# A change to a kernel

A Trainium2 kernel in raw Bass. Each change is traced through the code before it is run; then its result is given, and at the end why.

## The inputs

The reference program's inputs, by name, type and shape:

~~~text
dense_ctx: float32 [512, 16]
ids: int32 [512, 39]
tbl_0: float32 [12500, 32]
tbl_1: float32 [12500, 32]
tbl_2: float32 [12500, 32]
tbl_3: float32 [1250, 32]
tbl_4: float32 [1000, 32]
tbl_5: float32 [125000, 32]
tbl_6: float32 [12500, 32]
tbl_7: float32 [125000, 32]
tbl_8: float32 [125000, 32]
tbl_9: float32 [12500, 32]
tbl_10: float32 [1000, 32]
tbl_11: float32 [12500, 32]
tbl_12: float32 [125000, 32]
tbl_13: float32 [1250, 32]
tbl_14: float32 [1250, 32]
tbl_15: float32 [1000, 32]
tbl_16: float32 [1250, 32]
tbl_17: float32 [125000, 32]
tbl_18: float32 [12500, 32]
tbl_19: float32 [12500, 32]
tbl_20: float32 [12500, 32]
tbl_21: float32 [12500, 32]
tbl_22: float32 [1250, 32]
tbl_23: float32 [1000, 32]
tbl_24: float32 [1000, 32]
tbl_25: float32 [12500, 32]
tbl_26: float32 [125000, 32]
tbl_27: float32 [1000, 32]
tbl_28: float32 [1250, 32]
tbl_29: float32 [1250, 32]
tbl_30: float32 [1000, 32]
tbl_31: float32 [12500, 32]
tbl_32: float32 [1250, 32]
tbl_33: float32 [1000, 32]
tbl_34: float32 [1250, 32]
tbl_35: float32 [1250, 32]
tbl_36: float32 [1000, 32]
tbl_37: float32 [1250, 32]
tbl_38: float32 [12500, 32]
W_top1: float32 [208, 512]
b_top1: float32 [512]
W_top2: float32 [512, 256]
b_top2: float32 [256]
W_top3: float32 [256, 1]
L0_rec_W1: float32 [1521, 128]
L0_rec_W2: float32 [2496, 128]
~~~

## The kernel

This version passes the check below.

~~~python
from contextlib import ExitStack
import numpy as np
import concourse.bass as bass
from concourse import mybir
F32 = mybir.dt.float32
BF16 = mybir.dt.bfloat16
I32 = mybir.dt.int32
U32 = mybir.dt.uint32
ALU = mybir.AluOpType
ACT = mybir.ActivationFunctionType
P = 128
B = 512
F = 39
D = 32
K1 = 128
J = K1 // 2
K2 = 128
DENSE = 16
GROUPS = B // P
PAIRS = 4
COLS = P * D // PAIRS
CH = COLS // 2
QUADS = COLS // P
QB = P // D
SHIFTS = F // 2 + 1
PER_TILE = P // F
TILES = -(-SHIFTS // PER_TILE)
ROWS = [F * min(PER_TILE, SHIFTS - PER_TILE * t) for t in range(TILES)]
X3 = 3 * F
PIECES = 3
FP = F // PIECES
M1, M2 = 512, 256
HX = J + F
NZ = 4
ROUNDS = [(0, 3), (3, 6), (6, 8)]
TB = 8
def field_choices():
    m = np.zeros((3, F, 1 + TILES, PER_TILE, F), np.float32)
    for i in range(F):
        for r in range(PER_TILE):
            m[:, i, 0, r, i] = 1
            for t in range(TILES):
                if PER_TILE * t + r < SHIFTS:
                    m[:, (i + PER_TILE * t + r) % F, 1 + t, r, i] = 1
    return m.reshape(X3, (1 + TILES) * X3)
def pair_rows(s):
    n = F - s
    runs = [((0, n, s), (0, n, F * s))]
    if s:
        runs.append(((n, s, (F + 1) * n + s - F), (n, s, (F + 1) * n + F * (s - F))))
    return runs
def dlrm_tower(nc, dense, ids, tables, w_top1, b_top1, w_top2, b_top2, w_top3, w1, w2,
               choices, ident, ident16, out):
    with ExitStack() as ctx:
        def sb(name, shape, dt=F32):
            return ctx.enter_context(nc.sbuf_tensor(name, shape, dt))
        def sem(name):
            return ctx.enter_context(nc.semaphore(name))
        slots = ctx.enter_context(nc.psum_tensor("slots", [P, 2, COLS], F32))
        ps_h = ctx.enter_context(nc.psum_tensor("ps_h", [P, CH], F32))
        ps_t = ctx.enter_context(nc.psum_tensor("ps_t", [P, CH], F32))
        ps_x = ctx.enter_context(nc.psum_tensor("ps_x", [P, CH], F32))
        ps_g = ctx.enter_context(nc.psum_tensor("ps_g", [P, CH], F32))
        ids_sb = sb("ids_sb", [P, GROUPS * F], I32)
        idx = sb("idx", [P, F], I32)
        emb = sb("emb", [P, F, D])
        rest = sb("rest", [P, F, D])
        parts = sb("parts", [P, D, X3], BF16)
        xt = sb("xt", [X3, 2 * P * D], BF16)
        choice = sb("choice", [X3, 1 + TILES, X3], BF16)
        id32 = sb("id32", [P, P])
        id16 = sb("id16", [P, P], BF16)
        w_pq = sb("w_pq", [X3, TILES, J])
        w_qp = sb("w_qp", [X3, TILES, J])
        w_pair = sb("w_pair", [X3, TILES, J])
        w_c2 = sb("w_c2", [J, F, K2])
        w_f1 = sb("w_f1", [HX, F, J])
        xa = sb("xa", [X3, 2, COLS])
        z = sb("z", [P, NZ, COLS])
        h_sb = sb("h_sb", [P, CH])
        hx = sb("hx", [P, 2, QUADS, HX])
        xdiag = sb("xdiag", [P, 2, QUADS, QB * F])
        gram = sb("gram", [HX, F, B])
        dense_sb = sb("dense_sb", [P, GROUPS, DENSE])
        w_t1a = sb("w_t1a", [J + DENSE, M1])
        w_t1b = sb("w_t1b", [K2, M1])
        w_t2 = sb("w_t2", [P, M1 // P, M2])
        w_t3 = sb("w_t3", [P, M2 // P])
        bias1 = sb("bias1", [P, M1 // P])
        bias2 = sb("bias2", [P, M2 // P])
        za = sb("za", [J + DENSE, B])
        y_sb = sb("y_sb", [1, B])
        conv2 = sb("conv2", [K2, B])
        top1 = z[:, 0:2, :].rearrange("p a (c b) -> p (a c) b", b=B)
        top2 = z[:, 2, :].rearrange("p (c b) -> p c b", b=B)
        ids_loaded = sem("ids_loaded")
        choice_loaded = sem("choice_loaded")
        ident_loaded = sem("ident_loaded")
        wpair_loaded = sem("wpair_loaded")
        wcin_loaded = sem("wcin_loaded")
        top_loaded = sem("top_loaded")
        out_stored = sem("out_stored")
        idx_ready = sem("idx_ready")
        idx_seen = sem("idx_seen")
        gathered = [sem(f"gathered{p}") for p in range(PIECES)]
        part1_made = sem("part1_made")
        rest_made = sem("rest_made")
        part2_made = sem("part2_made")
        part3_made = sem("part3_made")
        turned = sem("turned")
        turned_copied = sem("turned_copied")
        zero_done = sem("zero_done")
        wqp_zero = sem("wqp_zero")
        wpair_made = sem("wpair_made")
        a_chosen = sem("a_chosen")
        a_copied = sem("a_copied")
        b_chosen = sem("b_chosen")
        z_made = [sem("z_made0"), sem("z_made1")]
        h_summed = sem("h_summed")
        h_copied = sem("h_copied")
        h_turned = sem("h_turned")
        hx_copied = sem("hx_copied")
        x_turned = sem("x_turned")
        x_copied = sem("x_copied")
        gram_done = sem("gram_done")
        gram_copied = sem("gram_copied")
        dense_turned = sem("dense_turned")
        dense_copied = sem("dense_copied")
        cin_done = sem("cin_done")
        cin_copied = sem("cin_copied")
        top1_done = sem("top1_done")
        top1_act = sem("top1_act")
        top1_dve = sem("top1_dve")
        top2_done = sem("top2_done")
        top2_act = sem("top2_act")
        top2_dve = sem("top2_dve")
        y_done = sem("y_done")
        y_copied = sem("y_copied")
        SLOT = [0, 1, 0, 1, 0, 1, 1]
        RANK = [0, 0, 1, 1, 2, 2, 3]
        PER_SLOT = [3, 4]
        def z_count(k, t):
            return k * PER_SLOT[SLOT[t]] + (RANK[t] + 1)
        def xt_base(g):
            return (g % 2) * (P * D)
        block = ctx.enter_context(nc.Block())
        @block.sync
        def _(sp):
            sp.dma_start(ids_sb[:].rearrange("p (g f) -> p g f", g=GROUPS),
                         ids.rearrange("(g p) f -> p g f", p=P)).then_inc(ids_loaded, 16)
            sp.dma_start(choice[:], choices.rearrange("p (m r) -> p m r", r=X3)).then_inc(choice_loaded, 16)
            sp.dma_start(id16[:], ident16).then_inc(ident_loaded, 16)
            sp.dma_start(id32[:], ident).then_inc(ident_loaded, 16)
            for s in range(SHIFTS):
                t, r = s // PER_TILE, s % PER_TILE
                for run_pq, run_qp in pair_rows(s):
                    for dst, (i0, n, row) in ((w_pq, run_pq), (w_qp, run_qp)):
                        if dst is w_qp and s == 0:
                            continue
                        src = w1[row:row + (F + 1) * (n - 1) + 1:F + 1, 0:J]
                        sp.dma_start(dst[F * r + i0:F * r + i0 + n, t, :], src).then_inc(wpair_loaded, 16)
            sp.dma_start(w_c2[:], w2.rearrange("(i j) k -> j i k", j=J)).then_inc(wcin_loaded, 16)
            sp.dma_start(w_f1[J:HX, :, :], w1[:, J:K1].rearrange("(i p) k -> p i k", p=F)).then_inc(wcin_loaded, 16)
            sp.dma_start(dense_sb[:], dense.rearrange("(g p) c -> p g c", p=P)).then_inc(top_loaded, 16)
            sp.dma_start(w_t1a[0:J, :], w_top1[0:J, :]).then_inc(top_loaded, 16)
            sp.dma_start(w_t1a[J:J + DENSE, :], w_top1[J + K2:J + K2 + DENSE, :]).then_inc(top_loaded, 16)
            sp.dma_start(w_t1b[:], w_top1[J:J + K2, :]).then_inc(top_loaded, 16)
            sp.dma_start(w_t2[:], w_top2.rearrange("(c p) m -> p c m", p=P)).then_inc(top_loaded, 16)
            with nc.allow_non_contiguous_dma(reason="a few hundred biases and weights, one per partition"):
                sp.dma_start(w_t3[:], w_top3.rearrange("(c p) o -> p (c o)", p=P)).then_inc(top_loaded, 16)
                sp.dma_start(bias1[:], b_top1.rearrange("(c p) -> p c", p=P)).then_inc(top_loaded, 16)
                sp.dma_start(bias2[:], b_top2.rearrange("(c p) -> p c", p=P)).then_inc(top_loaded, 16)
            sp.wait_ge(y_copied, 1)
            sp.dma_start(out.rearrange("b o -> o b"), y_sb[:]).then_inc(out_stored, 16)
            sp.wait_ge(out_stored, 16)
        TOP_LOADS = 8
        WPAIR_LOADS = sum((1 if s == 0 else 2 * len(pair_rows(s))) for s in range(SHIFTS))
        @block.gpsimd
        def _(gp):
            def gather_group(g, first):
                for p in range(PIECES):
                    if not first:
                        gp.wait_ge(rest_made, PIECES * g + (p + 1 - PIECES))
                    gp.tensor_copy(idx[:, p * FP:(p + 1) * FP],
                                   ids_sb[:, bass.ds(g * F + p * FP, FP)]).then_inc(idx_ready, 1)
                    gp.wait_ge(idx_ready, PIECES * g + (p + 1))
                    gp.sem_inc(idx_seen, 1)
                    for f in range(p * FP, (p + 1) * FP):
                        gp.indirect_dma_start(
                            out=emb[:, f, :], out_offset=None, in_=tables[f],
                            in_offset=bass.IndirectOffsetOnAxis(ap=idx[:, f:f + 1].bitcast(U32), axis=0),
                        ).then_inc(gathered[p], 16)
            gp.wait_ge(ids_loaded, 16)
            gather_group(0, True)
            with gp.Fori(1, GROUPS) as g:
                gather_group(g, False)
        @block.tensor
        def _(pe):
            def turn_batch(g, n):
                bank = (ps_t, ps_x)[n % 2][0:X3, :].bitcast(BF16)
                for e in range(TB):
                    mm = pe.transpose(bank[:, e * P:(e + 1) * P], parts[:, n * TB + e, :], id16[:, :])
                mm.then_inc(turned, 1)
            def choose(k, g, j, which, slot, signal):
                rows = X3 if which == 0 else ROWS[which - 1]
                for c in range(2):
                    mm = pe.matmul(slots[0:rows, slot, c * CH:(c + 1) * CH], choice[:, which, 0:rows],
                                   xt[:, bass.ds(xt_base(g) + (j * COLS + c * CH), CH)], start=True, stop=True)
                mm.then_inc(signal, 1)
            def choose_a(k, g, j):
                choose(k, g, j, 0, 0, a_chosen)
            def choose_b(k, g, j, t, first=False):
                if t == 0:
                    pe.wait_ge(a_copied, k + 1)
                elif t == 1:
                    if not first:
                        pe.wait_ge(z_made[1], PER_SLOT[1] * k)
                else:
                    before = t - 2 if t < 6 else 5
                    pe.wait_ge(z_made[SLOT[t]], z_count(k, before))
                choose(k, g, j, 1 + t, SLOT[t], b_chosen)
            def sum_tile(k, j, t, first):
                if t == 0 and not first:
                    pe.wait_ge(h_copied, k)
                pe.wait_ge(z_made[SLOT[t]], z_count(k, t))
                for c in range(2):
                    mm = pe.matmul(ps_h[c * J:(c + 1) * J, :], w_pair[0:ROWS[t], t, :],
                                   z[0:ROWS[t], (TILES * j + t) % NZ, c * CH:(c + 1) * CH],
                                   start=(t == 0), stop=(t == TILES - 1))
                if t == TILES - 1:
                    mm.then_inc(h_summed, 1)
            def turn_h(kp):
                pe.wait_ge(h_copied, kp + 1)
                pe.wait_ge(hx_copied, kp + 1)
                for q in range(CH // P):
                    mm = pe.transpose(ps_t[:, q * P:(q + 1) * P], h_sb[:, q * P:(q + 1) * P], id32[:, :])
                mm.then_inc(h_turned, 1)
            def turn_x(k, g, j, first):
                if not first:
                    pe.wait_ge(x_copied, k)
                for q in range(QUADS):
                    mm = pe.matmul(ps_x[:, q * F:(q + 1) * F],
                                   xt[:, bass.ds(xt_base(g) + (j * COLS + q * P), P)],
                                   choice[:, 0, 0:F], start=True, stop=True)
                mm.then_inc(x_turned, 1)
            def gram_round(kp, par, r):
                if r == 0:
                    pe.wait_ge(hx_copied, kp + 2)
                    pe.wait_ge(x_copied, kp + 1)
                pe.wait_ge(gram_copied, len(ROUNDS) * kp + r + 1)
                q0, q1 = ROUNDS[r]
                for q in range(q0, q1):
                    mm = pe.matmul(ps_g[0:HX, (q - q0) * QB * F:(q - q0 + 1) * QB * F], hx[:, par, q, :],
                                   xdiag[:, par, q, :], start=True, stop=True)
                mm.then_inc(gram_done, 1)
            def chunk_pair(g, j, first=False, last=False):
                k = g * PAIRS + j
                turns = j == PAIRS - 1 and not last
                gn, jn = (g + 1, 0) if j == PAIRS - 1 else (g, j + 1)
                for t in range(TILES):
                    sum_tile(k, j, t, first)
                    if t + 2 < TILES - 1:
                        choose_b(k, g, j, t + 2)
                    if t == 4 and not last:
                        if turns:
                            pe.wait_ge(turned_copied, (D // TB) * (g + 2))
                        pe.wait_ge(z_made[0], z_count(k, 4))
                        choose_a(k + 1, gn, jn)
                    if t == 5:
                        choose_b(k, g, j, 6)
                    if t == 6 and not last:
                        choose_b(k + 1, gn, jn, 0)
                        choose_b(k + 1, gn, jn, 1)
                    if t == 0 and not first:
                        turn_h(k - 1)
                    if t == 1:
                        turn_x(k, g, j, first)
                    if turns and t == 2:
                        pe.wait_ge(part3_made, PIECES * (g + 2))
                        if not first:
                            pe.wait_ge(hx_copied, k + 1)
                        turn_batch(g + 1, 0)
                        pe.wait_ge(x_copied, k + 1)
                        turn_batch(g + 1, 1)
                    if turns and t == 3:
                        for n in range(2, D // TB):
                            pe.wait_ge(turned_copied, (D // TB) * (g + 1) + (n - 1))
                            turn_batch(g + 1, n)
                    if 3 <= t < 3 + len(ROUNDS) and not first:
                        gram_round(k - 1, (j - 1) % 2, t - 3)
            pe.wait_ge(ident_loaded, 32)
            pe.wait_ge(top_loaded, 16 * TOP_LOADS)
            for g in range(GROUPS):
                mm = pe.transpose(ps_h[0:DENSE, g * P:(g + 1) * P], dense_sb[:, g, :], id32[:, :])
            mm.then_inc(dense_turned, 1)
            pe.wait_ge(part3_made, PIECES)
            for n in range(D // TB):
                if n >= 2:
                    pe.wait_ge(turned_copied, n - 1)
                turn_batch(0, n)
            pe.wait_ge(choice_loaded, 16)
            pe.wait_ge(turned_copied, D // TB)
            choose_a(0, 0, 0)
            choose_b(0, 0, 0, 0)
            choose_b(0, 0, 0, 1, first=True)
            pe.wait_ge(wpair_made, 1)
            pe.wait_ge(dense_copied, 1)
            chunk_pair(0, 0, first=True)
            with pe.Fori(0, GROUPS - 1) as g:
                for j in range(1, PAIRS):
                    chunk_pair(g, j)
                chunk_pair(g + 1, 0)
            for j in range(1, PAIRS):
                chunk_pair(GROUPS - 1, j, last=(j == PAIRS - 1))
            kl = GROUPS * PAIRS - 1
            turn_h(kl)
            for r in range(len(ROUNDS)):
                gram_round(kl, kl % 2, r)
            pe.wait_ge(gram_copied, len(ROUNDS) * (kl + 1) + 1)
            pe.wait_ge(wcin_loaded, 32)
            for i in range(F):
                pe.matmul(slots[:, 0, 0:B], w_c2[:, i, :], gram[0:J, i, :], start=(i == 0), stop=(i == F - 1))
                mm = pe.matmul(slots[0:J, 0, B:2 * B], w_f1[J:HX, i, :], gram[J:HX, i, :],
                               start=(i == 0), stop=(i == F - 1))
            mm.then_inc(cin_done, 1)
            pe.wait_ge(cin_copied, 2)
            top1_banks = [slots[:, 1, 0:B], slots[:, 1, B:2 * B], ps_h[:, :], ps_t[:, :]]
            for m in range(M1 // P):
                pe.matmul(top1_banks[m], w_t1a[:, m * P:(m + 1) * P], za[:, :], start=True, stop=False)
                pe.matmul(top1_banks[m], w_t1b[:, m * P:(m + 1) * P], conv2[:, :],
                          start=False, stop=True).then_inc(top1_done, 1)
            top2_banks = [ps_x[:, :], ps_g[:, :]]
            for c in range(M1 // P):
                if c % 2 == 0:
                    pe.wait_ge(top1_act, c // 2 + 1)
                else:
                    pe.wait_ge(top1_dve, c // 2 + 1)
                for m in range(M2 // P):
                    mm = pe.matmul(top2_banks[m], w_t2[:, c, m * P:(m + 1) * P], top1[:, c, :],
                                   start=(c == 0), stop=(c == M1 // P - 1))
                    if c == M1 // P - 1:
                        mm.then_inc(top2_done, 1)
            pe.wait_ge(top2_act, 1)
            pe.matmul(slots[0:1, 0, 0:B], w_t3[:, 0:1], top2[:, 0, :], start=True, stop=False)
            pe.wait_ge(top2_dve, 1)
            pe.matmul(slots[0:1, 0, 0:B], w_t3[:, 1:2], top2[:, 1, :], start=False, stop=True).then_inc(y_done, 1)
        @block.scalar
        def _(act):
            def part1(g, p):
                act.wait_ge(gathered[p], 16 * FP * (g + 1))
                fs = slice(p * FP, (p + 1) * FP)
                act.copy(parts[:, :, p * FP:(p + 1) * FP].rearrange("p d f -> p f d"),
                         emb[:, fs, :]).then_inc(part1_made, 1)
            def part2(g, p):
                act.wait_ge(rest_made, PIECES * g + (p + 1))
                act.copy(parts[:, :, F + p * FP:F + (p + 1) * FP].rearrange("p d f -> p f d"),
                         rest[:, p * FP:(p + 1) * FP, :]).then_inc(part2_made, 1)
            def copy_turned(g, n):
                act.wait_ge(turned, (D // TB) * g + (n + 1))
                bank = (ps_t, ps_x)[n % 2][0:X3, :].bitcast(BF16)
                dst = xt[:, bass.ds(xt_base(g), P * D)].rearrange("p (b d) -> p d b", d=D)
                act.copy(dst[:, n * TB:(n + 1) * TB, :],
                         bank.rearrange("p (e b) -> p e b", e=TB)).then_inc(turned_copied, 1)
            def copy_a(k, j):
                act.wait_ge(a_chosen, k + 1)
                act.copy(xa[:, j % 2, :], slots[0:X3, 0, :]).then_inc(a_copied, 1)
            def copy_h(kp):
                act.wait_ge(h_summed, kp + 1)
                act.copy(h_sb[:, :], ps_h[:, :]).then_inc(h_copied, 1)
            def copy_hx(kp, par):
                act.wait_ge(h_turned, kp + 1)
                act.copy(hx[:, par, :, 0:J].rearrange("p (c q) m -> p q c m", c=2),
                         ps_t[:, :].rearrange("p (q c m) -> p q c m", c=2, m=J)).then_inc(hx_copied, 1)
            def copy_x(k, par):
                act.wait_ge(x_turned, k + 1)
                src = ps_x[:, 0:QUADS * F].rearrange("p (q f) -> p q f", f=F)
                act.copy(hx[:, par, :, J:HX], src)
                for y in range(QB):
                    rows = slice(y * D, (y + 1) * D)
                    op = act.copy(xdiag[rows, par, :, y * F:(y + 1) * F], src[rows])
                op.then_inc(x_copied, 1)
            def copy_gram(gp_, jp, r):
                kp = gp_ * PAIRS + jp
                act.wait_ge(gram_done, len(ROUNDS) * kp + (r + 1))
                q0, q1 = ROUNDS[r]
                n = (q1 - q0) * QB
                b0 = gp_ * P + (jp * (P // PAIRS) + q0 * QB)
                act.copy(gram[:, :, bass.ds(b0, n)].rearrange("p i b -> p b i"),
                         ps_g[0:HX, 0:n * F].rearrange("p (b i) -> p b i", i=F)).then_inc(gram_copied, 1)
            def chunk_pair(g, j, first=False, last=False):
                k = g * PAIRS + j
                gp_, jp = (g, j - 1) if j else (g - 1, PAIRS - 1)
                splits = j >= 1 and not (isinstance(g, int) and g == GROUPS - 1)
                if not first:
                    copy_h(k - 1)
                    copy_hx(k - 1, jp % 2)
                if splits:
                    part1(g + 1, j - 1)
                copy_x(k, j % 2)
                if splits:
                    part2(g + 1, j - 1)
                if splits and j == PAIRS - 1:
                    for n in range(D // TB):
                        copy_turned(g + 1, n)
                if not first:
                    copy_gram(gp_, jp, 0)
                if not last:
                    copy_a(k + 1, j + 1)
                if not first:
                    copy_gram(gp_, jp, 1)
                    copy_gram(gp_, jp, 2)
            act.sem_inc(hx_copied, 1)
            act.sem_inc(gram_copied, 1)
            act.wait_ge(top_loaded, 16 * TOP_LOADS)
            act.wait_ge(dense_turned, 1)
            act.copy(za[J:J + DENSE, :], ps_h[0:DENSE, :]).then_inc(dense_copied, 1)
            for p in range(PIECES):
                part1(0, p)
                part2(0, p)
            for n in range(D // TB):
                copy_turned(0, n)
            copy_a(0, 0)
            act.wait_ge(zero_done, 1)
            chunk_pair(0, 0, first=True)
            with act.Fori(0, GROUPS - 1) as g:
                for j in range(1, PAIRS):
                    chunk_pair(g, j)
                chunk_pair(g + 1, 0)
            for j in range(1, PAIRS):
                chunk_pair(GROUPS - 1, j, last=(j == PAIRS - 1))
            kl = GROUPS * PAIRS - 1
            copy_h(kl)
            copy_hx(kl, kl % 2)
            for r in range(len(ROUNDS)):
                copy_gram(GROUPS - 1, PAIRS - 1, r)
            act.wait_ge(cin_done, 1)
            act.copy(conv2[:, :], slots[:, 0, 0:B]).then_inc(cin_copied, 1)
            top1_banks = [slots[:, 1, 0:B], slots[:, 1, B:2 * B], ps_h[:, :], ps_t[:, :]]
            for m in range(0, M1 // P, 2):
                act.wait_ge(top1_done, m + 1)
                act.activation(top1[:, m, :], top1_banks[m], ACT.Relu, bias=bias1[:, m:m + 1]).then_inc(top1_act, 1)
            act.wait_ge(top2_done, 1)
            act.activation(top2[:, 0, :], ps_x[:, :], ACT.Relu, bias=bias2[:, 0:1]).then_inc(top2_act, 1)
        @block.vector
        def _(dv):
            def make_rest(g, p):
                dv.wait_ge(part1_made, PIECES * g + (p + 1))
                fs = slice(p * FP, (p + 1) * FP)
                dv.tensor_tensor(rest[:, fs, :], emb[:, fs, :],
                                 parts[:, :, p * FP:(p + 1) * FP].rearrange("p d f -> p f d"),
                                 ALU.subtract).then_inc(rest_made, 1)
            def part3(g, p):
                dv.wait_ge(part2_made, PIECES * g + (p + 1))
                dv.tensor_tensor(parts[:, :, 2 * F + p * FP:2 * F + (p + 1) * FP].rearrange("p d f -> p f d"),
                                 rest[:, p * FP:(p + 1) * FP, :],
                                 parts[:, :, F + p * FP:F + (p + 1) * FP].rearrange("p d f -> p f d"),
                                 ALU.subtract).then_inc(part3_made, 1)
            def make_z(k, j, t):
                if t == 0:
                    dv.wait_ge(a_copied, k + 1)
                dv.wait_ge(b_chosen, TILES * k + (t + 1))
                n = ROWS[t]
                dv.tensor_tensor(z[0:n, (TILES * j + t) % NZ, :], xa[0:n, j % 2, :], slots[0:n, SLOT[t], :],
                                 ALU.mult).then_inc(z_made[SLOT[t]], 1)
            def chunk_pair(g, j):
                k = g * PAIRS + j
                splits = j >= 1 and not (isinstance(g, int) and g == GROUPS - 1)
                for t in range(TILES):
                    make_z(k, j, t)
                    if splits and t == 1:
                        make_rest(g + 1, j - 1)
                    if splits and t == 2:
                        part3(g + 1, j - 1)
            dv.memset(w_qp[0:F, 0, :], 0.0)
            dv.memset(xdiag[:, :, :, :], 0.0).then_inc(zero_done, 1)
            for p in range(PIECES):
                make_rest(0, p)
                part3(0, p)
            dv.wait_ge(wpair_loaded, 16 * WPAIR_LOADS)
            dv.tensor_tensor(w_pair[:, 0:TILES - 1, :], w_pq[:, 0:TILES - 1, :], w_qp[:, 0:TILES - 1, :], ALU.add)
            dv.tensor_tensor(w_pair[0:ROWS[-1], TILES - 1, :], w_pq[0:ROWS[-1], TILES - 1, :],
                             w_qp[0:ROWS[-1], TILES - 1, :], ALU.add).then_inc(wpair_made, 1)
            chunk_pair(0, 0)
            with dv.Fori(0, GROUPS - 1) as g:
                for j in range(1, PAIRS):
                    chunk_pair(g, j)
                chunk_pair(g + 1, 0)
            for j in range(1, PAIRS):
                chunk_pair(GROUPS - 1, j)
            dv.wait_ge(cin_done, 1)
            dv.tensor_copy(za[0:J, :], slots[0:J, 0, B:2 * B]).then_inc(cin_copied, 1)
            top1_banks = [slots[:, 1, 0:B], slots[:, 1, B:2 * B], ps_h[:, :], ps_t[:, :]]
            for m in range(1, M1 // P, 2):
                dv.wait_ge(top1_done, m + 1)
                dv.tensor_scalar(top1[:, m, :], top1_banks[m], bias1[:, m:m + 1], 0.0, ALU.add,
                                 ALU.max).then_inc(top1_dve, 1)
            dv.wait_ge(top2_done, 2)
            dv.tensor_scalar(top2[:, 1, :], ps_g[:, :], bias2[:, 1:2], 0.0, ALU.add, ALU.max).then_inc(top2_dve, 1)
            dv.wait_ge(y_done, 1)
            dv.tensor_copy(y_sb[:, :], slots[0:1, 0, 0:B]).then_inc(y_copied, 1)
TABLES = [f"tbl_{f}" for f in range(F)]
OTHERS = ["dense_ctx", "ids", "W_top1", "b_top1", "W_top2", "b_top2", "W_top3", "L0_rec_W1", "L0_rec_W2"]
def kernel(**inputs):
    import ml_dtypes
    import concourse.bacc as bacc
    from concourse.bass_utils import run_bass_kernel_spmd
    nc = bacc.Bacc("TRN2", target_bir_lowering=False, num_devices=1)
    arrays, ap = {}, {}
    def give(name, a):
        arrays[name] = a
        ap[name] = nc.dram_tensor(name, a.shape, mybir.dt.from_np(a.dtype), kind="ExternalInput").ap()
    for name in TABLES + OTHERS:
        give(name, np.ascontiguousarray(inputs[name]))
    give("choices", field_choices().astype(ml_dtypes.bfloat16))
    give("ident", np.eye(P, dtype=np.float32))
    give("ident16", np.eye(P, dtype=np.float32).astype(ml_dtypes.bfloat16))
    out = nc.dram_tensor("y", (B, 1), F32, kind="ExternalOutput").ap()
    dlrm_tower(nc, ap["dense_ctx"], ap["ids"], [ap[t] for t in TABLES], ap["W_top1"], ap["b_top1"], ap["W_top2"],
               ap["b_top2"], ap["W_top3"], ap["L0_rec_W1"], ap["L0_rec_W2"], ap["choices"], ap["ident"],
               ap["ident16"], out)
    r = run_bass_kernel_spmd(nc, [arrays], core_ids=[0])
    return r.results[0]["y"]
~~~

## The check

Each version is built for the chip and then run in the instruction-level simulator with its race detector on. The run must end, and the outputs must be finite and agree with the reference within bounds. A version can fail by a data race, a semaphore race, a deadlock, NaN or inf, wrong values, a read of memory that it has not written, or a refusal by the build. The simulator fills memory that was never written with NaN and refuses most reads of bytes that still belong to an earlier tile.

## Change 1, to the kernel above

~~~diff
--- before.py
+++ after.py
@@ -27,8 +27,8 @@
 TILES = -(-SHIFTS // PER_TILE)
 ROWS = [F * min(PER_TILE, SHIFTS - PER_TILE * t) for t in range(TILES)]
 X3 = 3 * F
-PIECES = 3
-FP = F // PIECES
+CUTS = [0, 17, 32, F]
+PIECES = len(CUTS) - 1
 M1, M2 = 512, 256
 HX = J + F
 NZ = 4
@@ -181,11 +181,11 @@
                 for p in range(PIECES):
                     if not first:
                         gp.wait_ge(rest_made, PIECES * g + (p + 1 - PIECES))
-                    gp.tensor_copy(idx[:, p * FP:(p + 1) * FP],
-                                   ids_sb[:, bass.ds(g * F + p * FP, FP)]).then_inc(idx_ready, 1)
+                    f0, f1 = CUTS[p], CUTS[p + 1]
+                    gp.tensor_copy(idx[:, f0:f1], ids_sb[:, bass.ds(g * F + f0, f1 - f0)]).then_inc(idx_ready, 1)
                     gp.wait_ge(idx_ready, PIECES * g + (p + 1))
                     gp.sem_inc(idx_seen, 1)
-                    for f in range(p * FP, (p + 1) * FP):
+                    for f in range(f0, f1):
                         gp.indirect_dma_start(
                             out=emb[:, f, :], out_offset=None, in_=tables[f],
                             in_offset=bass.IndirectOffsetOnAxis(ap=idx[:, f:f + 1].bitcast(U32), axis=0),
@@ -201,28 +201,19 @@
                 for e in range(TB):
                     mm = pe.transpose(bank[:, e * P:(e + 1) * P], parts[:, n * TB + e, :], id16[:, :])
                 mm.then_inc(turned, 1)
-            def choose(k, g, j, which, slot, signal):
+            def choose(g, j, which, slot, signal):
                 rows = X3 if which == 0 else ROWS[which - 1]
                 for c in range(2):
                     mm = pe.matmul(slots[0:rows, slot, c * CH:(c + 1) * CH], choice[:, which, 0:rows],
                                    xt[:, bass.ds(xt_base(g) + (j * COLS + c * CH), CH)], start=True, stop=True)
                 mm.then_inc(signal, 1)
-            def choose_a(k, g, j):
-                choose(k, g, j, 0, 0, a_chosen)
-            def choose_b(k, g, j, t, first=False):
+            def choose_b(k, g, j, t):
                 if t == 0:
                     pe.wait_ge(a_copied, k + 1)
-                elif t == 1:
-                    if not first:
-                        pe.wait_ge(z_made[1], PER_SLOT[1] * k)
-                else:
-                    before = t - 2 if t < 6 else 5
-                    pe.wait_ge(z_made[SLOT[t]], z_count(k, before))
-                choose(k, g, j, 1 + t, SLOT[t], b_chosen)
+                choose(g, j, 1 + t, SLOT[t], b_chosen)
             def sum_tile(k, j, t, first):
                 if t == 0 and not first:
                     pe.wait_ge(h_copied, k)
-                pe.wait_ge(z_made[SLOT[t]], z_count(k, t))
                 for c in range(2):
                     mm = pe.matmul(ps_h[c * J:(c + 1) * J, :], w_pair[0:ROWS[t], t, :],
                                    z[0:ROWS[t], (TILES * j + t) % NZ, c * CH:(c + 1) * CH],
@@ -258,19 +249,20 @@
                 turns = j == PAIRS - 1 and not last
                 gn, jn = (g + 1, 0) if j == PAIRS - 1 else (g, j + 1)
                 for t in range(TILES):
-                    sum_tile(k, j, t, first)
+                    pe.wait_ge(z_made[SLOT[t]], z_count(k, t))
                     if t + 2 < TILES - 1:
-                        choose_b(k, g, j, t + 2)
-                    if t == 4 and not last:
+                        choose(g, j, t + 3, SLOT[t], b_chosen)
+                    elif t == 4 and not last:
                         if turns:
                             pe.wait_ge(turned_copied, (D // TB) * (g + 2))
-                        pe.wait_ge(z_made[0], z_count(k, 4))
-                        choose_a(k + 1, gn, jn)
-                    if t == 5:
-                        choose_b(k, g, j, 6)
-                    if t == 6 and not last:
+                        choose(gn, jn, 0, SLOT[t], a_chosen)
+                    elif t == 5:
+                        choose(g, j, TILES, SLOT[t], b_chosen)
+                    elif t == 6 and not last:
+                        choose(gn, jn, 2, SLOT[t], b_chosen)
+                    sum_tile(k, j, t, first)
+                    if t == 5 and not last:
                         choose_b(k + 1, gn, jn, 0)
-                        choose_b(k + 1, gn, jn, 1)
                     if t == 0 and not first:
                         turn_h(k - 1)
                     if t == 1:
@@ -289,10 +281,6 @@
                     if 3 <= t < 3 + len(ROUNDS) and not first:
                         gram_round(k - 1, (j - 1) % 2, t - 3)
             pe.wait_ge(ident_loaded, 32)
-            pe.wait_ge(top_loaded, 16 * TOP_LOADS)
-            for g in range(GROUPS):
-                mm = pe.transpose(ps_h[0:DENSE, g * P:(g + 1) * P], dense_sb[:, g, :], id32[:, :])
-            mm.then_inc(dense_turned, 1)
             pe.wait_ge(part3_made, PIECES)
             for n in range(D // TB):
                 if n >= 2:
@@ -300,11 +288,10 @@
                 turn_batch(0, n)
             pe.wait_ge(choice_loaded, 16)
             pe.wait_ge(turned_copied, D // TB)
-            choose_a(0, 0, 0)
+            choose(0, 0, 0, 0, a_chosen)
             choose_b(0, 0, 0, 0)
-            choose_b(0, 0, 0, 1, first=True)
+            choose_b(0, 0, 0, 1)
             pe.wait_ge(wpair_made, 1)
-            pe.wait_ge(dense_copied, 1)
             chunk_pair(0, 0, first=True)
             with pe.Fori(0, GROUPS - 1) as g:
                 for j in range(1, PAIRS):
@@ -316,6 +303,10 @@
             turn_h(kl)
             for r in range(len(ROUNDS)):
                 gram_round(kl, kl % 2, r)
+            pe.wait_ge(top_loaded, 16 * TOP_LOADS)
+            for g in range(GROUPS):
+                mm = pe.transpose(ps_h[0:DENSE, g * P:(g + 1) * P], dense_sb[:, g, :], id32[:, :])
+            mm.then_inc(dense_turned, 1)
             pe.wait_ge(gram_copied, len(ROUNDS) * (kl + 1) + 1)
             pe.wait_ge(wcin_loaded, 32)
             for i in range(F):
@@ -323,6 +314,7 @@
                 mm = pe.matmul(slots[0:J, 0, B:2 * B], w_f1[J:HX, i, :], gram[J:HX, i, :],
                                start=(i == 0), stop=(i == F - 1))
             mm.then_inc(cin_done, 1)
+            pe.wait_ge(dense_copied, 1)
             pe.wait_ge(cin_copied, 2)
             top1_banks = [slots[:, 1, 0:B], slots[:, 1, B:2 * B], ps_h[:, :], ps_t[:, :]]
             for m in range(M1 // P):
@@ -347,14 +339,14 @@
         @block.scalar
         def _(act):
             def part1(g, p):
-                act.wait_ge(gathered[p], 16 * FP * (g + 1))
-                fs = slice(p * FP, (p + 1) * FP)
-                act.copy(parts[:, :, p * FP:(p + 1) * FP].rearrange("p d f -> p f d"),
+                act.wait_ge(gathered[p], 16 * (CUTS[p + 1] - CUTS[p]) * (g + 1))
+                fs = slice(CUTS[p], CUTS[p + 1])
+                act.copy(parts[:, :, CUTS[p]:CUTS[p + 1]].rearrange("p d f -> p f d"),
                          emb[:, fs, :]).then_inc(part1_made, 1)
             def part2(g, p):
                 act.wait_ge(rest_made, PIECES * g + (p + 1))
-                act.copy(parts[:, :, F + p * FP:F + (p + 1) * FP].rearrange("p d f -> p f d"),
-                         rest[:, p * FP:(p + 1) * FP, :]).then_inc(part2_made, 1)
+                act.copy(parts[:, :, F + CUTS[p]:F + CUTS[p + 1]].rearrange("p d f -> p f d"),
+                         rest[:, CUTS[p]:CUTS[p + 1], :]).then_inc(part2_made, 1)
             def copy_turned(g, n):
                 act.wait_ge(turned, (D // TB) * g + (n + 1))
                 bank = (ps_t, ps_x)[n % 2][0:X3, :].bitcast(BF16)
@@ -411,9 +403,6 @@
                     copy_gram(gp_, jp, 2)
             act.sem_inc(hx_copied, 1)
             act.sem_inc(gram_copied, 1)
-            act.wait_ge(top_loaded, 16 * TOP_LOADS)
-            act.wait_ge(dense_turned, 1)
-            act.copy(za[J:J + DENSE, :], ps_h[0:DENSE, :]).then_inc(dense_copied, 1)
             for p in range(PIECES):
                 part1(0, p)
                 part2(0, p)
@@ -433,6 +422,8 @@
             copy_hx(kl, kl % 2)
             for r in range(len(ROUNDS)):
                 copy_gram(GROUPS - 1, PAIRS - 1, r)
+            act.wait_ge(dense_turned, 1)
+            act.copy(za[J:J + DENSE, :], ps_h[0:DENSE, :]).then_inc(dense_copied, 1)
             act.wait_ge(cin_done, 1)
             act.copy(conv2[:, :], slots[:, 0, 0:B]).then_inc(cin_copied, 1)
             top1_banks = [slots[:, 1, 0:B], slots[:, 1, B:2 * B], ps_h[:, :], ps_t[:, :]]
@@ -445,15 +436,15 @@
         def _(dv):
             def make_rest(g, p):
                 dv.wait_ge(part1_made, PIECES * g + (p + 1))
-                fs = slice(p * FP, (p + 1) * FP)
+                fs = slice(CUTS[p], CUTS[p + 1])
                 dv.tensor_tensor(rest[:, fs, :], emb[:, fs, :],
-                                 parts[:, :, p * FP:(p + 1) * FP].rearrange("p d f -> p f d"),
+                                 parts[:, :, CUTS[p]:CUTS[p + 1]].rearrange("p d f -> p f d"),
                                  ALU.subtract).then_inc(rest_made, 1)
             def part3(g, p):
                 dv.wait_ge(part2_made, PIECES * g + (p + 1))
-                dv.tensor_tensor(parts[:, :, 2 * F + p * FP:2 * F + (p + 1) * FP].rearrange("p d f -> p f d"),
-                                 rest[:, p * FP:(p + 1) * FP, :],
-                                 parts[:, :, F + p * FP:F + (p + 1) * FP].rearrange("p d f -> p f d"),
+                dv.tensor_tensor(parts[:, :, 2 * F + CUTS[p]:2 * F + CUTS[p + 1]].rearrange("p d f -> p f d"),
+                                 rest[:, CUTS[p]:CUTS[p + 1], :],
+                                 parts[:, :, F + CUTS[p]:F + CUTS[p + 1]].rearrange("p d f -> p f d"),
                                  ALU.subtract).then_inc(part3_made, 1)
             def make_z(k, j, t):
                 if t == 0:
~~~

### Trace

1. Hunks in order:
- Constants: `CUTS = [0, 17, 32, F]`, `PIECES` = 3; `FP` goes.
- GpSimd: `idx`, `ids_sb` and the gathers use the cuts.
- PE helpers: `choose` loses `k`; `choose_a` goes; `choose_b` loses its waits for t >= 1; `sum_tile` loses its `z_made` wait.
- `chunk_pair` on PE: `z_made` wait first, then choose, then sum; the next pair's tile 0 is chosen at t == 5.
- PE start and end: dense transposes into `ps_h` go after the last gram round; the `dense_copied` wait goes before top1.
- ACT: `part1` and `part2` use cuts; the `za[J:J+DENSE]` copy moves after the last `copy_gram`; the `top_loaded` wait goes.
- DVE: `make_rest` and `part3` use cuts.

2. Cuts. Sizes are 17, 15 and 7, total 39. ACT waits `16 * (CUTS[p + 1] - CUTS[p]) * (g + 1)`; piece 0 needs 272, 544, 816, 1088 and the gathers of piece 0 add 17*16 = 272 per group. Piece 2 needs 112 per group, with 7 gathers. The full count is required each time, which is what the Trainium skill's DMA page demands for landed data. Are large values new? `wpair_loaded` already reaches 16*77 = 1232. Columns of `parts` run 0..39, 39..78 and 78..117 = X3, so all are written and nothing leaves bounds. No use of `FP` survives: the uses in `gather_group`, `part1`, `part2`, `make_rest` and `part3` are all replaced.

3. Reuse of `idx` and `emb` with uneven pieces. For group 1 piece 0 the wait is `rest_made` >= 1, that is rest(0,0), which followed `part1(0,0)`, which followed all 17 gathers. The same [0:17] range is rewritten, so index bytes and rows are free. Piece 2 waits for 3 and rewrites [32:39]. The `idx` copy is waited for through `idx_ready` before the gathers. Ordered.

4. Tile numbers and slots. TILES = 7, ROWS[6] = 78, SLOT = [0,1,0,1,0,1,1]. `choose(g, j, t + 3, SLOT[t], b_chosen)` for t = 0..3 selects tiles 2..5, since `which` is tile + 1, into slots 0,1,0,1, equal to SLOT[2..5]. At t = 4 which 0 goes to slot 0; at t = 5 which 7 is tile 6 in slot 1; at t = 6 which 2 is tile 1 in slot 1. The signature `choose(g, j, which, slot, signal)` matches every call, including `choose(0, 0, 0, 0, a_chosen)`.

5. Does the order of `b_chosen` increments still match `TILES * k + (t + 1)`? In pair 0: before the loop tiles 0, 1 (1, 2); t=0..3 give 3..6; t=5 gives tile 6 (7), then next tile 0 (8); t=6 gives next tile 1 (9). Pair 1 expects 8 for tile 0 and 9 for tile 1. The last pair issues nothing after tile 6, total 112 = 7*16. Exact.

6. PSUM slot overwrite. Tile t+2 follows the wait on z(k,t), whose make_z read that slot. Tile 6 into slot 1 follows z(k,5), count 4k+3. Next tile 1 into slot 1 follows z(k,6), count 4k+4, the same as the removed `PER_SLOT[1] * k` for the next k. The A choice in slot 0 follows z(k,4), count 3k+3. Next tile 0 in slot 0 waits `a_copied` >= k+2, met when `copy_a(k+1)` has read slot 0. Meanwhile DVE reads slot 1 for tile 6, in other banks. No bank conflict. `choose_b(0,0,0,1)` has no wait, but slot 1 is untouched before it.

7. The `z` ring is the sharper question: the choose now precedes `sum_tile(t)`, so can make_z overwrite a tile still unread? Tile n reuses the buffer of n-4. Tile t+2 is chosen after sums up to t-1, and needs the sum of t-2 finished. Tile 6 at t=5 follows sum 4; it needs sum 2. Next tile 0 (7) follows sum 5; needs 3. Next tile 1 (8) comes before sum 6 but after sum 5; needs 4. Next tile 2 (9) at t=0 follows sum 6; needs 5. The ring is continuous over groups since 28 % 4 = 0. The tensor engine page of the Trainium skill says matmuls start and complete in program order, so `b_chosen` on the later matmul covers the earlier sums. It closes with one sum to spare.

8. Buffer `xa`: `copy_a(k + 1, j + 1)` writes the half used by pair k-1. Its `a_chosen` follows z(k,4), and all tiles of k-1 were waited for on PE earlier. For j = 3, (4 % 2) = 0 equals the next pair's j = 0. Ordered.

9. Can the earlier `a_copied` wait at t == 5 deadlock? ACT reaches `copy_a(k+1)` after `copy_h`, `copy_hx`, `part1`, `copy_x`, `part2`, turned copies and `copy_gram(.., 0)`. These need turn_h (t=0), turn_x (t=1), turn_batch (t=2,3) and gram round 0 (t=3), all issued before t=5. Gram round 1 at t=4 waits gram_copied 3(k-1)+2, which round 0's copy gives. Gram round 2 comes after the new wait, but `copy_a` precedes `copy_gram(.., 1)` on ACT. In turning pairs, DVE's `make_rest` after z(1) needs `part1`, which needs turn_h at t=0; PE at t=2 waits z(2), then part3, with nothing from PE missing. The `turned_copied` wait at t=4 follows all four batches. In pair 0 no gram is needed, and `copy_a(1)` needs only x_turned and a_chosen 2. No cycle.

10. `xt` for the early choice: next group tile 0 at t=5 reads the half completed by `turned_copied` >= 4(g+2), waited at t=4. Ordered.

11. Dense move. PE writes `ps_h[0:16]` after `turn_h(kl)` waited `h_copied` 16, so the last ACT read of `ps_h` is over. `dense_sb` is covered by `top_loaded` >= 128 just before, `id32` by `ident_loaded` 32. ACT copies after `dense_turned`. PE meanwhile waits gram_copied 49: one initial increment plus 48 copies, all ahead of the dense copy on ACT, so no cycle. top1 writes `ps_h` after `dense_copied`, and reads `za` rows 64..79 after it and rows 0..63 after `cin_copied` 2. The first pair's sums write `ps_h` over both 64-partition halves with start at t=0, so they do not rely on the former dense write.

12. ACT lost its direct `top_loaded` wait; who protects `bias1` and `bias2`? ACT reads them after `top1_done`, incremented by PE after its own wait for all eight loads. DVE follows the same chain. That orders the reads. The removed `dense_copied` wait before pair 0 guarded the earlier use of `ps_h`, which is gone.

13. `sum_tile` now relies on the `z_made` wait at the loop top. Every call is in that loop, after that line. The wait value is unchanged, with DVE as the only incrementer of each semaphore; each value belongs to one increment. `h_copied` >= k still guards the restart of the `ps_h` accumulation. The gram rounds and `turn_x` keep their relative order.

14. Weighing: no fault was found. The riskiest access is make_z writing the `z` ring while sums lag by one more tile, and `NZ = 4` with the choose of tile t+2 behind the sum of t-1 closes it. The new `a_copied` position closes through `copy_a` standing before `copy_gram(gp_, jp, 1)`. The forecast is a pass.

Verdict before the run: it passes the check (chance of passing: 92 in 100).

### Result

The version passed the check.

## Why change 1 passed

A near version failed with a data race:

~~~text
PsumBankConflict: PSUM bank conflict (core 0): DVE READ(slots) and the earlier PE WRITE(slots) both use PSUM bank 0, partitions 0-31, and nothing orders them: the earlier instruction is PE instruction #77 and engine DVE is only synchronized with PE instructions through #76.
Prior Instruction I-543 :  PE Matmult wait:S[a_copied]>=2 out=[dt.float32@slots_set:[[2048, 117], [1, 512]]] in=[dt.bfloat16@xt_set+1024:[[8192, 117], [1, 512]], dt.bfloat16@choice_set+117:[[936, 117], [1, 117]]] start_tensor_calc=True stop_tensor_calc=True tile_size=(128, 128) tile_position=(0, 0) 
[cut]
~~~

From that version to this one (the hunks that bear on the fault; 11 others are left out):

~~~diff
--- before.py
+++ after.py
@@ -208,20 +208,11 @@
                                    xt[:, bass.ds(xt_base(g) + (j * COLS + c * CH), CH)], start=True, stop=True)
                 mm.then_inc(signal, 1)
-            def choose_a(k, g, j):
-                choose(k, g, j, 0, 0, a_chosen)
-            def choose_b(k, g, j, t, first=False):
+            def choose_b(k, g, j, t):
                 if t == 0:
                     pe.wait_ge(a_copied, k + 1)
-                elif t == 1:
-                    if not first:
-                        pe.wait_ge(z_made[1], PER_SLOT[1] * k)
-                else:
-                    before = t - 2 if t < 6 else 5
-                    pe.wait_ge(z_made[SLOT[t]], z_count(k, before))
-                choose(k, g, j, 1 + t, SLOT[t], b_chosen)
+                choose(g, j, 1 + t, SLOT[t], b_chosen)
             def sum_tile(k, j, t, first):
                 if t == 0 and not first:
                     pe.wait_ge(h_copied, k)
-                pe.wait_ge(z_made[SLOT[t]], z_count(k, t))
                 for c in range(2):
                     mm = pe.matmul(ps_h[c * J:(c + 1) * J, :], w_pair[0:ROWS[t], t, :],
@@ -261,16 +252,16 @@
                     pe.wait_ge(z_made[SLOT[t]], z_count(k, t))
                     if t + 2 < TILES - 1:
-                        choose(k, g, j, t + 3, SLOT[t], b_chosen)
+                        choose(g, j, t + 3, SLOT[t], b_chosen)
                     elif t == 4 and not last:
                         if turns:
                             pe.wait_ge(turned_copied, (D // TB) * (g + 2))
-                        choose(k + 1, gn, jn, 0, SLOT[t], a_chosen)
+                        choose(gn, jn, 0, SLOT[t], a_chosen)
                     elif t == 5:
-                        choose(k, g, j, TILES, SLOT[t], b_chosen)
+                        choose(g, j, TILES, SLOT[t], b_chosen)
                     elif t == 6 and not last:
-                        choose(k + 1, gn, jn, 2, SLOT[t], b_chosen)
-                        pe.wait_ge(a_copied, k + 2)
-                        choose(k + 1, gn, jn, 1, 0, b_chosen)
+                        choose(gn, jn, 2, SLOT[t], b_chosen)
                     sum_tile(k, j, t, first)
+                    if t == 5 and not last:
+                        choose_b(k + 1, gn, jn, 0)
                     if t == 0 and not first:
                         turn_h(k - 1)
~~~

The easiest place to break was the count behind `dv.wait_ge(b_chosen, TILES * k + (t + 1))`. It assumes that the increments of `b_chosen` come in tile order.

The version keeps this with `if t == 5 and not last: choose_b(k + 1, gn, jn, 0)`. That line stands after the choice of tile 6 and before the choice of next tile 1 at t == 6. Pair 0 therefore gives tile 6 count 7, next tile 0 count 8 and next tile 1 count 9. Inside `choose_b`, `a_copied` >= k + 2 guards slot 0.

The near version issued `choose(k + 1, gn, jn, 2, SLOT[t], b_chosen)` first, then waited on `a_copied`, then chose tile 0 into slot 0. At k = 0, count 8 belonged to tile 1, while DVE's `make_z` for tile 0 took 8 as its own signal.

The message fits. PE instruction #77 waits `a_copied`>=2, reads `choice_set+117` (which = 1, tile 0) and `xt_set+1024` (j = 1), and writes bank 0. DVE is synchronized only through #76, likely the last matmul of the tile 1 choice. The deciding rule comes from the code's counts and the message: reaching a count orders only the work issued up to that increment.

On a chip. No chip run of this version is shown, and a pass in the simulator leaves that open.

The trace in hindsight. The forecast was right. Step 5 decided it by listing tile 6, next tile 0 and next tile 1 as counts 7, 8 and 9; steps 6 and 9 closed the slot overwrite and the moved `a_copied` wait.

Step 9 is false in "`copy_a(1)` needs only x_turned and a_chosen 2": ACT also passes `act.wait_ge(zero_done, 1)` before `chunk_pair(0, 0, first=True)`. DVE's early memset of `xdiag` meets that wait, so no cycle arises.

The other counts hold on recount: 77 pair loads (1232), 112 tile choices, `gram_copied` 49 and the ring's 28 % 4 = 0. The pass settles, for the simulator, the doubts over deadlock, the `z` ring and the moved dense transposes.

To carry over. When choices that share one counting semaphore are reordered, list each increment with its tile and compare it with the count that the consumer takes for that tile. A wait for the right number can be met by another tile's write.
